# A change to a kernel

A Trainium2 kernel in raw Bass. Each change is traced through the code before it is run; then its result is given, and at the end why.

## The inputs

From the reference program:

~~~python
kernel_name = 'mk_gnn_preln_d2_gnn_r64_96c50f'
~~~

The reference program's inputs, by name, type and shape:

~~~text
x: float32 [50000, 128]
src: int32 [12500]
dst: int32 [12500]
edge_attr_128: float32 [12500, 128]
edge_weight1: float32 [12500, 1]
L0_gnn_W_in: float32 [128, 128]
L0_gnn_b_in: float32 [128]
L0_gnn_Wq: float32 [2, 128, 128]
L0_gnn_bq: float32 [2, 128]
L0_gnn_Wk: float32 [2, 128, 128]
L0_gnn_bk: float32 [2, 128]
L0_gnn_Wv: float32 [2, 128, 128]
L0_gnn_bv: float32 [2, 128]
L0_gnn_We: float32 [2, 1, 128]
L0_gnn_Wskip: float32 [2, 128, 128]
L0_gnn_bskip: float32 [2, 128]
L0_gnn_Wbeta: float32 [2, 384, 1]
L0_gnn_bn_gamma: float32 [2, 128]
L0_gnn_bn_beta: float32 [2, 128]
L1_gnn_u: float32 [64, 128]
L1_gnn_W1a: float32 [256, 256]
L1_gnn_b1a: float32 [256]
L1_gnn_W1b: float32 [256, 128]
L1_gnn_b1b: float32 [128]
L1_gnn_W2a: float32 [384, 256]
L1_gnn_b2a: float32 [256]
L1_gnn_W2b: float32 [256, 128]
L1_gnn_b2b: float32 [128]
~~~

## The kernel

This version passes the check below. Parts that the changes do not touch are left out, as marked.

~~~python
from collections import namedtuple
from contextlib import ExitStack, contextmanager
import concourse.bass as bass
from concourse import mybir
ALU = mybir.AluOpType
# ... lines 6 to 11 stand in the diff
CH = TILE * TILES
NCHUNK, ECHUNK = NODES // CH, EDGES // CH
SPLIT = 112
EPS = 1e-5
BIG = 1.0e37
MAPW = 16
NOWHERE = 1 << 20
AHEAD_CHUNKS = 4
AHEAD = 20
MAP0 = 12
def Group(**named):
    return namedtuple("Group", named)(**named)
def made(k):
    return k + AHEAD + 1
def pipeline(eng, n, unroll, stages, peel=0):
    head = max(lag for lag, _ in stages) + peel
    turns = (n - head) // unroll
    def peeled(t):
        for lag, stage in stages:
            if 0 <= t - lag < n:
                stage(t - lag, (t - lag) % unroll, (t - lag) // unroll)
    for t in range(head):
        peeled(t)
    with eng.Fori(0, turns) as i:
        for s in range(unroll):
            for lag, stage in stages:
                d = head + s - lag
                stage(unroll * i + d, d % unroll, i + d // unroll)
    for t in range(head + unroll * turns, n + head - peel):
        peeled(t)
def unrolled(n, ring, stages):
    for t in range(n + max(lag for lag, _ in stages)):
        for lag, stage in stages:
            if 0 <= t - lag < n:
                stage(t - lag, (t - lag) % ring, (t - lag) // ring)
@contextmanager
def phase(nc, name, also=()):
    sems, begin = [], []
    def sem(n, at=0):
        sems.append(nc.alloc_semaphore(f"{name}_{n}"))
        if at:
            begin.append((sems[-1], at))
        return sems[-1]
    def start(eng):
        for s, at in begin:
            eng.sem_inc(s, at)
    with ExitStack() as ctx:
        yield Group(
# ... lines 60 to 62 left out
            count=lambda n: sem(n),
# ... lines 64 to 97 left out
def norm_aggr(dve, st, mv, stats_seen, aggr_made):
    dve.sem_inc(stats_seen, 1)
    for j in range(st.shape[1]):
        last = dve.bn_aggr(mv[:, j], st[:, j])
    last.then_inc(aggr_made, 1)
def pair_stats(dve, x, st, sem):
    for t in range(0, x.shape[1], 2):
        last = dve.bn_stats(st[:, t:t + 2].rearrange("p t s -> p (t s)"), x[:, t:t + 2].rearrange("p t f -> p f t"))
    last.then_inc(sem, 1)
def norm_bias(dve, nb, mv, rstd, sem):
    dve.scalar_tensor_tensor(out=nb, in0=mv[:, :, 0], scalar=-1.0, in1=rstd, op0=ALU.mult, op1=ALU.mult).then_inc(sem, 1)
def norm_relu(act, xn, x, rstd, nb, sem):
    for j in range(x.shape[1]):
        last = act.activation(xn[:, j], x[:, j], ACT.Relu, bias=nb[:, j:j + 1], scale=rstd[:, j:j + 1])
    last.then_inc(sem, 1)
def to_T(pe, ps, rows, ident, sem):
    for j in range(TILES):
        last = pe.transpose(ps[:, j * TILE:(j + 1) * TILE], rows[:, j], ident[0:TILE, 0:TILE])
    last.then_inc(sem, 1)
def to_rows(pe, ps, t, ident, ordered, sem):
    for j in range(TILES):
        last = pe.transpose(ps[0:TILE, j * D:(j + 1) * D], tile_cols(t, j, ordered), ident[:])
    last.then_inc(sem, 1)
def first_layer_in(nc, a, w, scratch, early, edge):
    U, X, DST, SRC, HALF = 6, 18, 4, 5, TILES // 2
    chunks = NCHUNK + 2 * ECHUNK
    rounds = chunks // U
    with phase(nc, "first", (early.written, early.flagged)) as ph:
        index = ph.sb("index", [TILE, 2, 2, TILES], I32)
        x = ph.sb("x", [TILE, X, TILES, D])
        xn = ph.sb("xn", [TILE, 2, TILES, D])
        st = ph.sb("st", [TILE, 2, U * TILES, 3])
        rstd, nb = (ph.sb(n, [TILE, 2, U * TILES]) for n in ("rstd", "nb"))
        ve, half_bits, guess_bits = ph.sb("ve", [TILE, U * TILES]), ph.sb("half_bits", [TILE, U * TILES], I32), ph.sb("guess_bits", [TILE, U * TILES], I32)
        root, part = ph.sb("root", [TILE, 2, U * TILES]), ph.sb("part", [TILE, 2, U * TILES])
        h0, sig = ph.sb("h0", [128, 2, CH]), ph.sb("sig", [128, 2, CH])
        h1, y = ph.sb("h1", [128, DST, CH]), ph.sb("y", [128, SRC, CH])
        cont, ywn = ph.sb("cont", [128, 2, CH]), ph.sb("ywn", [128, CH])
        beta3, wskipT, gate_x, gate_cols = (ph.sb(n, [128, LAYERS, f]) for n, f in (("beta3", 3), ("wskipT", D), ("gate_x", D), ("gate_cols", 2)))
        ucol, b2a, w2u, ones = (ph.sb(n, [128, f]) for n, f in (("ucol", 1), ("b2a", 2), ("w2u", 256), ("ones", D)))
# ... lines 138 to 143 stand in the diff
        LOADED, LATER, GATE_STEPS = 16 * 9, 16 * 20, 4 * LAYERS + 5
        psT, psW, psX, psZ = ([ph.ps(f"{n}{s}") for s in range(2)] for n in ("psT", "psW", "psX", "psZ"))
        small, gate = psX[1], psZ[1]
        x_loaded = ph.loaded("x_loaded", X)
        index_loaded, flags_loaded = [ph.loaded(f"index_loaded{e}_", 2) for e in range(2)], ph.loaded("flags_loaded", 2)
        xd_stored = ph.stored("xd_stored", 2)
        h1_stored, y_stored = ph.stored("h1_stored", DST), ph.stored("y_stored", SRC)
        names = "stats rstd nb xn xn2 xT h0 w_in h1 xz sig y ystats ywn"
        m = Group(**{n: ph.stage(n + "_made") for n in names.split()})
        root_step = ph.count("root_step")
        x_full = lambda k: 32 if k % U < DST else 16 * TILES
        def chunk(k):
            q, r = k % U, k // U
            return (4 * r + q) * CH if q < DST else r * CH
        def h1_of(k):
            q, r = k % U, k // U
            return h1[:, q] if q < DST else (edge.hd if q == DST else edge.hs)[:, r]
        def kept(k, back=0):
            k -= back
            return made(5 * (k // U) + min(k % U, DST))
        with nc.Block() as block:
            @block.sync
            def _(sp):
                ph.start(sp)
                def load(k):
                    if k % U < DST:
                        hold(sp, ph.seen, m.xn, made(k - X))
                        hold(sp, ph.seen, m.xn2, made(k - X))
                        move_rows(sp, flat(x, k % X), rows_of(a["x"], chunk(k)), x_loaded[k % X])
                def load_index(k):
                    r, end = k // U, k % U - DST
                    if end < 0:
                        return
                    if r >= 2:
                        before = k - 2 * U
                        hold(sp, ph.seen, x_loaded[before % X], x_full(k) * (before // X + 1))
                    sp.dma_start(index[:, end, r % 2], index_slot(a["src" if end else "dst"], r * CH)).then_inc(index_loaded[end][r % 2], 16)
                def store_x(k):
                    if k % U == DST:
                        r = k // U
                        hold(sp, ph.seen, x_loaded[k % X], x_full(k) * (k // X + 1))
                        move_rows(sp, rows_of(scratch.xd, r * CH), flat(x, k % X), xd_stored[r % 2])
                def load_flags(k):
                    if k % U == DST:
                        r = k // U
                        if r == 0:
                            sp.wait_ge(early.flagged, 32)
                        hold(sp, ph.seen, m.ywn, made(r - 2))
                        sp.dma_start(cont[:, r % 2], run_row(scratch.ct, chunk(k) + 1)).then_inc(flags_loaded[r % 2], 16)
                def store_h(k):
                    q = k % U
                    if q < DST:
                        hold(sp, ph.seen, m.h1, made(k))
                        sp.dma_start(cols_of(scratch.hT, chunk(k)), h1[:, q]).then_inc(h1_stored[q], 16)
                def store_y(k):
                    q = k % U
                    if q != SRC:
                        hold(sp, ph.seen, m.y, kept(k))
                        sp.dma_start(cols_of(scratch.yT if q < DST else scratch.ywT, chunk(k)), y[:, q]).then_inc(y_stored[q], 16)
                def load_weights(k):
                    if k != DST:
                        return
                    sp.dma_start(w.W_in[:], a["L0_gnn_W_in"]).then_inc(loaded, 16)
                    for l in range(LAYERS):
                        sp.dma_start(w.Wskip[:, l], a["L0_gnn_Wskip"][l]).then_inc(loaded, 16)
                    sp.dma_start(w2u[:], a["L1_gnn_W2a"][256:384]).then_inc(loaded, 16)
                    for l in range(LAYERS):
                        sp.dma_start(w.Wq[:, l], a["L0_gnn_Wq"][l]).then_inc(later_loaded, 16)
                        sp.dma_start(w.Wk[:, l], a["L0_gnn_Wk"][l]).then_inc(later_loaded, 16)
                        sp.dma_start(w.Wv[:, l], a["L0_gnn_Wv"][l]).then_inc(later_loaded, 16)
                    for t, name in ((w.W1a, "W1a"), (w.W1b, "W1b"), (w.W2b, "W2b")):
                        sp.dma_start(t[:], a["L1_gnn_" + name].rearrange("(b k) m -> k b m", k=128)).then_inc(later_loaded, 16)
                    sp.dma_start(w.W2a[:], a["L1_gnn_W2a"][0:256].rearrange("(b k) m -> k b m", k=128)).then_inc(later_loaded, 16)
                def store_tables(k):
                    if k == 2 * U:
                        sp.wait_ge(flags_made, 1)
# ... lines 220 to 225 stand in the diff
                        move_rows(sp, scratch.node_map.rearrange("(p n) w -> p (n w)", p=TILE), ident_map[:].rearrange("p n w -> p (n w)"), early.written)
# ... lines 227 to 232 stand in the diff
                    for stored in sems:
                        sp.wait_ge(stored, 16 + 16 * rounds)
            @block.gpsimd
            def _(pool):
                last_node = pool.to_reg(NODES - 1)
                pool.memset(win[:], -1).then_inc(win_made, 1)
                pool.memset(ones[:], 1.0).then_inc(ones_made, 1)
                pool.memset(w.ident[:], 0.0).then_inc(ones_made, 1)
                pool.memset(w.heads[:], 0.0).then_inc(ones_made, 1)
                pool.memset(w.blocks[:], 0.0).then_inc(ones_made, 1)
                pool.memset(w.power[:], -0.5).then_inc(ones_made, 1)
                pool.memset(w.eps[:], EPS).then_inc(ones_made, 1)
                pool.memset(w.two[:], 2.0).then_inc(ones_made, 1)
                pool.wait_ge(ones_made, 7)
                pool.affine_select(out=w.ident[:], in_=w.ident[:], compare_op=ALU.not_equal, fill=1.0, base=0,
                                   pattern=[[-1, 128]], channel_multiplier=1).then_inc(ones_made, 1)
                def number_nodes(k):
                    if k == 3 * U:
                        pool.iota(ident_map[:], [[1, NODES // TILE], [0, MAPW]], base=0, channel_multiplier=NODES // TILE).then_inc(map_made, 1)
                def fetch(k):
                    r, q = k // U, k % U
                    if q < 2:
                        return
                    end, half = (q - 2) // 2, q % 2
                    to = r * U + DST + end
                    pool.wait_ge(index_loaded[end][r % 2], 16 * (r // 2) + 16)
                    pool.wait_ge(m.xn, made(to - X))
                    pool.wait_ge(m.xn2, made(to - X))
                    if end == 0:
                        pool.wait_ge(xd_stored[r % 2], 32 * (r // 2) + 16)
                    pool.sem_inc(ph.seen, 1)
                    for j in (2 * half, 2 * half + 1):
                        pool.indirect_dma_start(x[:, to % X, j], None, a["x"], bass.IndirectOffsetOnAxis(index[:, end, r % 2, j:j + 1], 0),
                                                bounds_check=last_node, oob_is_err=False).then_inc(x_loaded[to % X], 16)
                steps(chunks, [(0, fetch), (0, number_nodes)])
            @block.vector
            def _(dve):
                n = 0
                def after(ins):
                    nonlocal n
                    n += 1
                    ins.then_inc(root_step, 1)
                    dve.wait_ge(root_step, n)
                def stats(k):
                    q, r = k % U, k // U
                    dve.wait_ge(x_loaded[k % X], x_full(k) * (k // X + 1))
                    dve.wait_ge(m.nb, made(r - 2))
                    pair_stats(dve, x[:, k % X], st[:, r % 2, q * TILES:(q + 1) * TILES], m.stats)
                def make_gates(k):
                    if k != DST - 1:
                        return
                    g = 0
                    def next_gate(ins):
                        nonlocal g
                        g += 1
                        ins.then_inc(gate_step, 1)
                        dve.wait_ge(gate_step, g)
                    dve.wait_ge(loaded, LOADED)
                    dve.wait_ge(ones_made, 8)
                    for l in range(LAYERS):
                        next_gate(dve.tensor_tensor(gate_cols[:, l, 0:1], beta3[:, l, 0:1], beta3[:, l, 2:3], ALU.add))
                        next_gate(dve.tensor_tensor(gate_cols[:, l, 1:2], beta3[:, l, 1:2], beta3[:, l, 2:3], ALU.subtract))
                        next_gate(dve.tensor_scalar(w.gate_out[:, l], ones[:], gate_cols[:, l, 0:1], None, ALU.mult))
                        next_gate(dve.tensor_scalar(gate_x[:, l], ones[:], gate_cols[:, l, 1:2], None, ALU.mult))
                    next_gate(dve.tensor_scalar(w.minus[:], w.ident[:], -1.0, None, ALU.mult))
                    dve.wait_ge(products_made, 1)
                    next_gate(dve.tensor_copy(wskipT[:].rearrange("p l f -> p (l f)"), small[:, 0:LAYERS * D]))
                    for h in range(HEADS):
                        dve.memset(w.heads[h * HD:(h + 1) * HD, h * HD + 31:h * HD + 32], float(HD) ** -0.5)
# ... lines 302 to 307 stand in the diff
                    next_gate(dve.tensor_tensor(w.b2u[:], gate[:, 300:302], b2a[:], ALU.add))
                def make_ends(k):
                    if k == 3 * U:
                        after(dve.tensor_tensor(apart[:], win[:, 1:CH + 1], win[:, 2:CH + 2], ALU.not_equal))
                    elif k == 3 * U + 1:
                        after(dve.scalar_tensor_tensor(out=lifted[:], in0=win[:, 1:CH + 1], scalar=float(-NOWHERE), in1=apart[:], op0=ALU.add, op1=ALU.mult))
                    elif k == 3 * U + 2:
                        dve.tensor_scalar(endi[:], lifted[:], float(NOWHERE), None, ALU.add).then_inc(ends_made, 1)
                def guess_root(k):
                    if k % U != U - 1:
                        return
                    dve.wait_ge(m.stats, made(k))
                    after(dve.tensor_scalar(ve[:], st[:, k // U % 2, :, 2], 1.0 / D, EPS, ALU.mult, ALU.add))
                    after(dve.tensor_scalar(half_bits[:], ve[:].bitcast(I32), 1, None, ALU.logical_shift_right))
                    after(dve.tensor_scalar(guess_bits[:], half_bits[:], -1.0, float(0x5f3759df), ALU.mult, ALU.add))
                def newton(i):
                    def step(k):
                        if k % U != U - 1:
                            return
                        s = k // U % 2
                        guess = root[:, i - 1] if i else guess_bits[:].bitcast(F32)
                        after(dve.tensor_tensor(part[:, 0], ve[:], guess, ALU.mult))
                        after(dve.scalar_tensor_tensor(out=part[:, 1], in0=part[:, 0], scalar=-0.5, in1=guess, op0=ALU.mult, op1=ALU.mult))
                        if i == 2:
                            dve.wait_ge(m.xn, made(k - 2 * U))
                            dve.wait_ge(m.xn2, made(k - 2 * U))
                        after(dve.scalar_tensor_tensor(out=rstd[:, s] if i == 2 else root[:, i], in0=part[:, 1], scalar=1.5, in1=guess,
                                                       op0=ALU.add, op1=ALU.mult))
                        if i == 2:
                            dve.scalar_tensor_tensor(out=nb[:, s], in0=st[:, s, :, 1], scalar=-1.0, in1=rstd[:, s],
                                                     op0=ALU.mult, op1=ALU.mult).then_inc(m.nb, 1)
                    return step
                def make_xn(k):
                    q, s = k % U, k // U % 2
                    dve.wait_ge(m.nb, made(k // U))
                    dve.wait_ge(m.xT, made(k - 2))
                    for j in range(HALF):
                        i = q * TILES + j
                        last = dve.tensor_scalar(xn[:, k % 2, j], x[:, k % X, j], rstd[:, s, i:i + 1], nb[:, s, i:i + 1], ALU.mult, ALU.add)
                    last.then_inc(m.xn2, 1)
# ... lines 348 to 406 left out
            def _(act):
                with nc.allow_non_contiguous_dma(reason="one word a partition"):
# ... lines 409 to 415 left out
                    act.dma_start(win[1:ECHUNK - 1], bass.AP(d.tensor, d.offset + CH - 1, [[CH, ECHUNK - 2], [1, CH + 2]])).then_inc(dst_loaded, 16)
                    act.dma_start(win[0:1, 1:CH + 2], d[0:CH + 1].rearrange("(o e) -> o e", o=1)).then_inc(dst_loaded, 16)
                    act.dma_start(win[ECHUNK - 1:ECHUNK, 0:CH + 1], d[EDGES - CH - 1:EDGES].rearrange("(o e) -> o e", o=1)).then_inc(dst_loaded, 16)
# ... lines 419 to 440 left out
                def make_h1(k):
# ... lines 442 to 446 left out
                    elif k // U == MAP0:
                        act.wait_ge(early.written, 48)
# ... lines 449 to 456 left out
def batch_norm_space(ph):
    return Group(agg=ph.sb("bn_agg", [128, 3, 2]), sq=ph.sb("bn_sq", [128, 3]), tmp=ph.sb("bn_tmp", [128, 8]), rs=ph.sb("bn_rs", [128, 4]),
                 step=ph.count("bn_step"), powered=ph.count("bn_powered"))
BN_STEPS, BN_BEFORE_POWER = 16, 12
def batch_norm_scale(dve, w, l, b):
    n = 0
    ratio = EDGES / NODES
    agg, sq, tmp, rs = b.agg, b.sq, b.tmp, b.rs
    def after(ins):
        nonlocal n
        n += 1
        ins.then_inc(b.step, 1)
        dve.wait_ge(b.step, n)
    after(dve.bn_aggr(agg[:, 0], w.ystats[:]))
    after(dve.bn_aggr(agg[:, 1], w.wends[:]))
    after(dve.bn_aggr(agg[:, 2], w.ends[:]))
    after(dve.tensor_tensor(sq[:], agg[:, :, 0], agg[:, :, 0], ALU.mult))
    after(dve.tensor_tensor(sq[:], sq[:], agg[:, :, 1], ALU.add))
    after(dve.tensor_tensor(tmp[:, 0:1], agg[:, 1, 0:1], agg[:, 2, 0:1], ALU.subtract))
    after(dve.scalar_tensor_tensor(out=tmp[:, 1:2], in0=tmp[:, 0:1], scalar=ratio, in1=agg[:, 0, 0:1], op0=ALU.mult, op1=ALU.add))
    after(dve.tensor_tensor(tmp[:, 2:3], sq[:, 2:3], sq[:, 1:2], ALU.subtract))
    after(dve.scalar_tensor_tensor(out=tmp[:, 3:4], in0=tmp[:, 2:3], scalar=ratio, in1=sq[:, 0:1], op0=ALU.mult, op1=ALU.add))
    after(dve.tensor_tensor(tmp[:, 4:5], tmp[:, 1:2], tmp[:, 1:2], ALU.mult))
    after(dve.tensor_tensor(tmp[:, 5:6], tmp[:, 3:4], tmp[:, 4:5], ALU.subtract))
    after(dve.tensor_scalar(rs[:, 0:1], tmp[:, 5:6], 0.0, EPS, ALU.max, ALU.add))
    dve.wait_ge(b.powered, 1)
    after(dve.tensor_tensor(w.bn[:, 0:1], w.gamma[:, l:l + 1], rs[:, 1:2], ALU.mult))
    after(dve.tensor_scalar(w.bn_neg[:], w.bn[:, 0:1], -1.0, None, ALU.mult))
    after(dve.tensor_tensor(tmp[:, 6:7], tmp[:, 1:2], w.bn[:, 0:1], ALU.mult))
    after(dve.tensor_tensor(w.bn[:, 1:2], w.beta[:, l:l + 1], tmp[:, 6:7], ALU.subtract))
def batch_norm_power(pool, w, b):
    pool.wait_ge(b.step, BN_BEFORE_POWER)
    pool.tensor_tensor(b.rs[:, 1:2], b.rs[:, 0:1], w.power[:, 0:1], ALU.pow).then_inc(b.powered, 1)
def dense_second(nc, a, w, scratch, edge):
    U = 8
    with phase(nc, "second") as ph:
        yin = ph.sb("yin", [128, U, CH])
        hin = ph.sb("hin", [128, U, CH])
        h2 = ph.sb("h2", [128, 4, CH])
        rows = ph.sb("rows", [TILE, 6, TILES, D])
        y = ph.sb("y", [128, 8, CH])
        psR, psE, psXe, psZe = ph.ps("psR"), ph.ps("psE"), ph.ps("psXe"), ph.ps("psZe")
        psX = [ph.ps(f"psX{s}") for s in range(2)]
        psZ = [ph.ps(f"psZ{s}") for s in range(2)]
        y_loaded, h_loaded = ph.loaded("y_loaded", U // 2), ph.loaded("h_loaded", U // 2)
        rows_stored, rows_stored2 = (ph.stored(n, 3) for n in ("rows_stored", "rows_stored2"))
        y_stored = ph.stored("y_stored", 4)
        src, src_row = ph.sb("src", [TILE, NCHUNK], I32), w.src_row.rearrange("p c j -> p (c j)")
# ... lines 505 to 511 stand in the diff
        e_loaded, erows_stored = ph.loaded("e_loaded", 2), ph.stored("erows_stored", 2)
        e = Group(**{n: ph.stage(f"edge_{n}_made") for n in "yb bn bnw hn hw turned rows xz sig yw2 ywn ywstats init".split()})
        at = lambda c: ECHUNK - 1 - c
        def edges(stage, unit=4):
            def step(k, q, r):
                if k % unit == 0:
                    c = k // unit
                    stage(c, c % 2, c // 2)
            return step
        b = batch_norm_space(ph)
        with nc.Block() as block:
            @block.sync
            def _(sp):
                ph.start(sp)
                sp.dma_start(src.rearrange("p (c j) -> p c j", j=TILES), a["src"].rearrange("(c p j) -> p c j", p=TILE, j=TILES)).then_inc(src_loaded, 16)
                def load(t, q, r):
                    hold(sp, ph.seen, m.h2, made(2 * t + 1 - U))
                    sp.dma_start(pair_cols(yin, q), cols_of(scratch.yT, t * 2 * CH, 2 * CH)).then_inc(y_loaded[q], 16)
                    sp.dma_start(pair_cols(hin, q), cols_of(scratch.hT, t * 2 * CH, 2 * CH)).then_inc(h_loaded[q], 16)
                def store_rows(t, q, r):
                    hold(sp, ph.seen, m.rows, made(2 * t + 1))
                    dst, s = pair_rows(scratch.h2, t * 2 * CH), t % 3
                    sp.dma_start(dst[0:SPLIT], pair(rows, s)[0:SPLIT]).then_inc(rows_stored[s], 16)
                    sp.dma_start(dst[SPLIT:TILE], pair(rows, s)[SPLIT:TILE]).then_inc(rows_stored2[s], 16)
                def store_y(t, q, r):
                    hold(sp, ph.seen, m.y, made(2 * t + 1))
                    sp.dma_start(cols_of(scratch.yT, t * 2 * CH, 2 * CH), pair_cols(y, t % 4)).then_inc(y_stored[t % 4], 16)
# ... lines 539 to 545 stand in the diff
                unrolled(NCHUNK // 2, U // 2, [(0, load), (2, edges(load_edges, 2)), (5, store_rows), (6, edges(store_edges, 2)), (6, store_y)])
                for s in range(2):
                    sp.wait_ge(erows_stored[s], 16 + 32 * len(range(s, ECHUNK, 2)))
                for sems in (rows_stored, rows_stored2, y_stored):
                    for q in range(len(sems)):
                        sp.wait_ge(sems[q], 16 + 16 * len(range(q, NCHUNK // 2, len(sems))))
            @block.scalar
            def _(act):
                act.wait_ge(b.step, BN_STEPS)
                def bn(k, q, r):
                    act.wait_ge(y_loaded[q // 2], 16 * r + 16)
                    act.activation(yin[:, q], yin[:, q], ACT.Relu, bias=w.bn[:, 1:2], scale=w.bn[:, 0:1]).then_inc(m.bn, 1)
                def make_rows(k, q, r):
                    act.wait_ge(m.turned, made(k))
                    act.wait_ge(rows_stored[k // 2 % 3], 16 * (k // 6) + 16)
                    act.wait_ge(rows_stored2[k // 2 % 3], 16 * (k // 6) + 16)
                    act.copy(flat(rows, k % 6), psR[0:TILE]).then_inc(m.rows, 1)
                def make_sig(k, q, r):
                    act.wait_ge(m.xz, made(k))
                    act.wait_ge(m.ystats, made(k - 8))
                    act.wait_ge(y_stored[k // 2 % 4], 16 * (k // 8) + 16)
                    act.activation(y[:, k % 8], psZ[q % 2][:, 0:CH], ACT.Sigmoid, bias=w.gate_b[:, 1:2]).then_inc(m.sig, 1)
                def edges_bn(c, s, r):
                    act.wait_ge(e_loaded[s], 32 * r + 32)
                    act.wait_ge(e.yb, made(c))
                    act.wait_ge(e.hn, made(c - 1))
                    act.activation(eact[:], eyb[:, s], ACT.Relu, bias=w.bn[:, 1:2], scale=w.bn[:, 0:1]).then_inc(e.bn, 1)
                    act.activation(eyw[:, s], eyw[:, s], ACT.Relu, bias=w.bn[:, 1:2], scale=w.bn[:, 0:1]).then_inc(e.bnw, 1)
                def edges_sig(c, s, r):
                    act.wait_ge(e.turned, made(c))
                    act.wait_ge(erows_stored[s], 32 * r + 16)
                    act.copy(flat(erows, s), psE[0:TILE]).then_inc(e.rows, 1)
                    act.wait_ge(e.xz, made(c))
                    act.activation(eyw[:, s], psZe[:, 0:CH], ACT.Sigmoid, bias=w.gate_b[:, 1:2]).then_inc(e.sig, 1)
                unrolled(NCHUNK, U, [(3, make_sig), (0, bn), (3, make_rows), (3, edges(edges_bn)), (6, edges(edges_sig))])
            @block.gpsimd
            def _(pool):
                batch_norm_power(pool, w, b)
                last_node = pool.to_reg(NODES - 1)
                def look_up(k, q, r):
# ... lines 586 to 592 left out
            def _(dve):
# ... lines 594 to 613 left out
                def spread(c, s, r):
                    dve.wait_ge(e_loaded[s], 32 * r + 32)
                    dve.wait_ge(e.yb, made(c - 1))
                    dve.wait_ge(e.bn, made(c - 2))
                    dve.tensor_tensor_scan(eyb[:, s, ::-1], econt[:, s, ::-1], yd[:, at(c), ::-1], eyb[:, 1 - s, 0:1],
                                           ALU.mult, ALU.subtract).then_inc(e.yb, 1)
                def edges_h(c, s, r):
                    dve.wait_ge(e.bnw, made(c))
                    dve.tensor_tensor(eyw[:, s], eyw[:, s], hd[:, at(c)], ALU.add).then_inc(e.hw, 1)
                    dve.wait_ge(e.bn, made(c))
                    dve.wait_ge(e.hw, made(c))
                    dve.tensor_tensor(hd[:, at(c)], eact[:], hd[:, at(c)], ALU.add).then_inc(e.hn, 1)
                def edges_y(c, s, r):
                    dve.wait_ge(e.sig, made(c))
                    dve.scalar_tensor_tensor(out=eyw[:, s], in0=psXe[:, 0:CH], scalar=w.bskip[:, 1:2],
                                             in1=eyw[:, s], op0=ALU.add, op1=ALU.mult).then_inc(e.yw2, 1)
                    dve.wait_ge(e.yw2, made(c))
                    dve.scalar_tensor_tensor(out=eyw[:, s], in0=econt[:, s], scalar=-1.0, in1=eyw[:, s], op0=ALU.add, op1=ALU.mult).then_inc(e.ywn, 1)
                    dve.wait_ge(e.ywn, made(c))
                    dve.bn_stats(w.wends[:, c * 6:c * 6 + 6], eyw[:, s]).then_inc(e.ywstats, 1)
                dve.memset(eyb[:, 1, 0:1], 0.0).then_inc(e.init, 1)
# ... lines 635 to 639 left out
            def _(pe):
# ... lines 641 to 648 left out
                def turn_edges(c, s, r):
                    pe.wait_ge(e.hn, made(c))
                    pe.wait_ge(e.rows, made(c - 1))
                    to_rows(pe, psE, hd[:, at(c)], w.ident, True, e.turned)
                    pe.wait_ge(e.hw, made(c))
                    pe.wait_ge(e.yw2, made(c - 1))
                    pe.matmul(psZe[:, 0:CH], w.gate_h[:, 1], eyw[:, s], start=True, stop=True)
                    pe.matmul(psXe[:, 0:CH], w.Wskip[:, 1], eyw[:, s], start=True, stop=True).then_inc(e.xz, 1)
                unrolled(NCHUNK, U, [(2, skip), (2, turn), (5, edges(turn_edges))])
def dense_last(nc, a, w, scratch, out, ahead):
    U = 8
    with phase(nc, "last") as ph:
# ... lines 661 to 685 left out
        e_loaded, e_stored = ph.loaded("e_loaded", 2), ph.stored("e_stored", 2)
        e = Group(**{n: ph.stage(f"edge_{n}_made") for n in "bn h3 turned rows".split()})
        e_col = lambda c: (ECHUNK - 1) * CH - c * CH
# ... lines 689 to 694 left out
        with nc.Block() as block:
            @block.sync
            def _(sp):
# ... lines 698 to 714 left out
                def load_edges(c, s, r):
                    hold(sp, ph.seen, e.rows, made(c - 2))
                    sp.dma_start(eyn[:, s], cols_of(scratch.ydT, e_col(c))).then_inc(e_loaded[s], 16)
                    sp.dma_start(ehd[:, s], cols_of(scratch.hdT, e_col(c))).then_inc(e_loaded[s], 16)
                    move_rows(sp, flat(exd, s), rows_of(scratch.xd, e_col(c)), e_loaded[s])
                def store_edges(c, s, r):
                    hold(sp, ph.seen, e.rows, made(c))
                    move_rows(sp, rows_of(scratch.x1, NODES + (ECHUNK - 1) * CH - c * CH), flat(erows, s), e_stored[s])
                unrolled(NCHUNK // 2, U // 2, [(0, load), (2, edges(load_edges, 2)), (4, store_x1), (6, edges(store_edges, 2)), (9, store_o)])
                for s in range(2):
                    sp.wait_ge(e_stored[s], 16 + 32 * len(range(s, ECHUNK, 2)))
# ... lines 726 to 731 left out
            def _(act):
# ... lines 733 to 753 left out
                def edges_bn(c, s, r):
                    act.wait_ge(e_loaded[s], 64 * r + 64)
# ... lines 756 to 759 left out
            def _(pool):
# ... lines 761 to 770 left out
                for s in range(2):
                    pool.wait_ge(e_stored[s], 16 + 32 * len(range(s, ECHUNK, 2)))
# ... lines 773 to 775 left out
                last_row = pool.to_reg(NODES + EDGES - 1)
# ... lines 777 to 874 left out
def compact_flags(scratch):
    t = scratch.ct[0:1, 0:CH + 1]
    return bass.AP(t.tensor, t.offset, [[CH, ECHUNK], [1, CH + 1]])
def run_row(table, col0):
    return table[0:1, bass.ds(col0, CH)].to_broadcast([128, CH])
def cont_window(scratch, col0):
    return scratch.ct[0:1, col0:col0 + CH + 1].to_broadcast([128, CH + 1])
def attention(nc, a, w, scratch, l, edge):
    U, C = 4, ECHUNK
    EARLY = C if l else 10
    with phase(nc, f"att{l}") as ph:
# ... lines 886 to 907 left out
        win_loaded, made_first = ph.count("win_loaded"), ph.count("made_first")
        idx_loaded, moved = ph.loaded("idx_loaded", U), ph.loaded("moved", U)
        if l == 0:
            idx = ph.sb("idx", [TILE, C, TILES], I32)
            er = ph.sb("er", [TILE, C, TILES, MAPW], I32)
        else:
            rows = ph.sb("rows", [TILE, U, TILES, D])
        hd_stored, yd_stored = ph.count("hd_stored"), ph.count("yd_stored")
        names = "xT hs qk qs kj prod score weight spread v vs pv o xz gated xo sig dx gx y yn ystats"
        m = Group(**{n: ph.stage(n + "_made") for n in names.split()})
        compact, shifted, exps_made = (ph.count(n) for n in ("compact_step", "shifted", "exps_made"))
        counted, rcnt_stored = ph.count("counted"), ph.count("rcnt_stored")
        LAST = C - 1
        with nc.Block() as block:
            @block.sync
            def _(sp):
# ... lines 924 to 927 left out
                def load_index(k):
# ... lines 929 to 931 left out
                    sp.dma_start(idx[:, k], index_slot(scratch.end_index, k * CH)).then_inc(idx_loaded[q], 16)
# ... lines 933 to 963 left out
                if l == 1:
                    sp.wait_ge(counted, 1)
                    sp.dma_start(scratch.rcnt.rearrange("o (c e) -> (o c) e", e=CH), bwd[0:C]).then_inc(rcnt_stored, 16)
# ... lines 967 to 1024 left out
            def _(pool):
                last_row = pool.to_reg(NODES + EDGES - 1 if l else NODES - 1)
# ... lines 1027 to 1074 left out
            def _(dve):
# ... lines 1076 to 1138 left out
                def count(k):
                    nonlocal before
                    if k == 15:
                        after(dve.memset(ex[:], 1.0))
                        after(dve.tensor_tensor_scan(fwd[:], cont[:, 0:CH], ex[:], 0.0, ALU.mult, ALU.add))
                    elif k == 16:
                        before, _ = across(fwd, zsum, through, ALU.add)
                    elif k == 17:
                        after(dve.scalar_tensor_tensor(out=run[:], in0=hflag[:], scalar=before, in1=fwd[:], op0=ALU.mult, op1=ALU.add))
                        dve.reciprocal(bwd[:], run[:]).then_inc(counted, 1)
                before = None
                steps(C, [(0, product), (0, prepare)] + [(0, count)] * l)
# ... lines 1151 to 1208 left out
def edge_last(nc, a, w, scratch, out, ahead):
    U, X = 4, 2 * AHEAD_CHUNKS
    N2 = 2 * TILES
    with phase(nc, "elast", ahead.x_loaded + ahead.moved) as ph:
# ... lines 1213 to 1218 left out
        ends = ph.sb("ends", [TILE, U, TILES], I32)
# ... lines 1220 to 1227 left out
        cont, rcnt = ph.sb("cont", [128, U, CH]), ph.sb("rcnt", [128, U, CH])
# ... lines 1229 to 1241 left out
        with nc.Block() as block:
            @block.sync
            def _(sp):
# ... lines 1245 to 1254 left out
                def load_run(k, q, r):
                    hold(sp, ph.seen, m.mean, made(k - U))
                    sp.dma_start(cont[:, q], run_row(scratch.ct, k * CH)).then_inc(run_loaded[q], 16)
                    sp.dma_start(rcnt[:, q], run_row(scratch.rcnt, k * CH)).then_inc(run_loaded[q], 16)
                def load_ends(k, q, r):
                    if not (isinstance(r, int) and r == 0):
                        hold(sp, ph.seen, placed[q], per * r)
                    sp.dma_start(ends[:, q], index_slot(scratch.end_index, k * CH)).then_inc(ends_loaded[q], 16)
                unrolled(ECHUNK, U, [(0, load), (4, load_attr), (4, load_run), (9, load_ends)])
            @block.gpsimd
            def _(pool):
                last_row = pool.to_reg(NODES + EDGES - 1)
# ... lines 1267 to 1276 left out
                unrolled(ECHUNK, U, [(0, fetch), (12, place)])
                for q in range(U):
                    pool.wait_ge(placed[q], per * len(range(q, ECHUNK, U)))
            @block.vector
            def _(dve):
# ... lines 1282 to 1303 left out
                def total(k, q, r):
# ... lines 1305 to 1311 left out
                    dve.tensor_tensor(from_edge(mean[:, s]), by_row(tot[:, s]), by_row(rcnt[:, q]), ALU.mult).then_inc(m.mean, 1)
# ... lines 1313 to 1322 left out
                unrolled(ECHUNK, U, [(2, bias), (0, stats), (6, output), (3, add_bias), (4, total), (5, half2), (3, half)])
            @block.tensor
            def _(pe):
# ... lines 1326 to 1362 left out
                    pe.wait_ge(m.mean, made(k))
                    pe.wait_ge(m.hid20, made(k - 1))
                    pe.wait_ge(m.hid21, made(k - 1))
                    for h in range(2):
                        pe.matmul(psG[h][:, 0:CH], w.W2a[:, 0, h * 128:(h + 1) * 128], g[:, q, 0], start=True, stop=False)
                        last = pe.matmul(psG[h][:, 0:CH], w.W2a[:, 1, h * 128:(h + 1) * 128], mean[:, q % 2], start=False, stop=True)
                    last.then_inc(m.hidden2, 1)
                unrolled(ECHUNK, U, [(3, turn), (6, output), (4, message), (3, turn_attr), (5, hidden2), (3, hidden)])
            @block.scalar
            def _(act):
                def deviation(k, q, r):
                    act.wait_ge(m.stats, made(k))
                    act.wait_ge(m.rstd, made(k - U))
                    act.activation(sd[:, q], st[:, q, :, 2], ACT.Sqrt, bias=w.eps[0:TILE, 0:1], scale=1.0 / D).then_inc(m.sd, 1)
                def make_xn(k, q, r):
                    act.wait_ge(m.nb, made(k))
                    act.wait_ge(m.xT, made(k - 2))
                    norm_relu(act, xn[:, q % 2], x_of(k), rstd[:, q], nb[:, q], m.xn)
                def make_g(k, q, r):
                    act.wait_ge(m.xT, made(k))
                    act.wait_ge(m.hidden2, made(k - U))
                    act.activation(g[:, q, 0], psT[0][:, 0:CH], ACT.Identity)
                    act.activation(g[:, q, 1], psT[1][:, 0:CH], ACT.Identity).then_inc(m.g, 1)
                def make_msg(k, q, r):
                    act.wait_ge(m.psm, made(k))
                    act.wait_ge(m.tot, made(k - 2))
                    act.activation(by_edge(msg[:, q % 2]), by_tile(psM), ACT.Identity, bias=w.b1b[:, 0:1]).then_inc(m.msg, 1)
                def make_eT(k, q, r):
                    act.wait_ge(m.eaT, made(k))
                    act.wait_ge(m.hidden, made(k - 2))
                    act.activation(eT[:, q % 2], psT[0][:, 0:CH], ACT.Identity).then_inc(m.eT, 1)
                def half(k, q, r):
                    act.wait_ge(m.hidden, made(k))
                    act.wait_ge(m.psm, made(k - 2))
                    act.activation(hid[:, q % 2, 0], psH[0][:, 0:CH], ACT.Relu, bias=w.b1a[:, 0:1]).then_inc(m.hid0, 1)
                def half2(k, q, r):
                    act.wait_ge(m.hidden2, made(k))
                    act.wait_ge(m.o_ps, made(k - 2))
                    act.activation(hid2[:, q % 2, 0], psG[0][:, 0:CH], ACT.Relu, bias=w.b2u[:, 0:1]).then_inc(m.hid20, 1)
                unrolled(ECHUNK, U, [(3, make_g), (2, make_xn), (4, make_msg), (3, make_eT), (5, half2), (3, half), (1, deviation)])
# ... lines 1403 to 1409 stand in the diff
        xd=dram("xd_rows", (EDGES, D)), x1d=dram("x1d_rows", (EDGES, D)),
        hdT=dram("hdT", (128, EDGES)), ydT=dram("ydT", (128, EDGES)),
        ywT=dram("ywT", (128, EDGES)))
    with ExitStack() as ctx:
        sb = lambda n, s, d=F32: ctx.enter_context(nc.sbuf_tensor(n, s, d))
        L = LAYERS
        w = Group(
            W_in=sb("W_in", [128, D]), Wq=sb("Wq", [128, L, D]), Wk=sb("Wk", [128, L, D]), Wv=sb("Wv", [128, L, D]),
            Wskip=sb("Wskip", [128, L, D]), We=sb("We", [1, L, D]), We_col=sb("We_col", [128, L]), gate_h=sb("gate_h", [128, L, D]),
            gate_out=sb("gate_out", [128, L, D]), heads=sb("heads", [128, D + 32]), blocks=sb("blocks", [128, D]), ident=sb("ident", [128, 128]), minus=sb("minus", [128, 128]),
            W1a=sb("W1a", [128, 2, 256]), W1b=sb("W1b", [128, 2, D]), W2a=sb("W2a", [128, 2, 256]),
            W2b=sb("W2b", [128, 2, D]), b_in=sb("b_in", [128, 1]), bq=sb("bq", [128, L]), bk=sb("bk", [128, L]),
            bv=sb("bv", [128, L]), bskip=sb("bskip", [128, L]), gamma=sb("gamma", [128, L]), beta=sb("beta", [128, L]),
            gate_b=sb("gate_b", [128, L]), b1a=sb("b1a", [128, 2]),
            b1b=sb("b1b", [128, 1]), b2u=sb("b2u", [128, 2]), b2b=sb("b2b", [TILE, D]),
            power=sb("power", [128, 2 * TILES]), eps=sb("eps", [128, 2 * TILES]), two=sb("two", [128, 1]),
            ystats=sb("ystats", [128, 6 * NCHUNK]), ends=sb("ends", [128, 6 * ECHUNK]), wends=sb("wends", [128, 6 * ECHUNK]),
            bn=sb("bn", [128, 2]), bn_neg=sb("bn_neg", [128, 1]),
            src_row=sb("src_row", [TILE, ECHUNK, TILES], I32))
        with ExitStack() as resident:
            kept = lambda n, s, d=F32: resident.enter_context(nc.sbuf_tensor(n, s, d))
            edge = Group(hd=kept("hd", [128, ECHUNK, CH]), hs=kept("hs", [128, ECHUNK, CH]))
            map_words = edge.hd[0:TILE, MAP0:ECHUNK].rearrange("p c e -> p (c e)")[:, 0:NODES // TILE * MAPW].bitcast(I32)
            early = Group(ident_map=map_words.rearrange("p (n w) -> p n w", w=MAPW),
                          written=nc.alloc_semaphore("maps_written"), flagged=nc.alloc_semaphore("flags_written"))
            first_layer_in(nc, a, w, scratch, early, edge)
            attention(nc, a, w, scratch, 0, edge)
            dense_second(nc, a, w, scratch, edge)
            attention(nc, a, w, scratch, 1, edge)
        with ExitStack() as both:
            outer = lambda n, s, d=F32: both.enter_context(nc.sbuf_tensor("ahead_" + n, s, d))
            sems = lambda n: [nc.alloc_semaphore(f"ahead_{n}{q}") for q in range(AHEAD_CHUNKS)]
            ahead = Group(x=outer("x", [TILE, AHEAD_CHUNKS, 2 * TILES, D]),
                          x_loaded=sems("x_loaded"), moved=sems("moved"))
            dense_last(nc, a, w, scratch, out, ahead)
            edge_last(nc, a, w, scratch, out, ahead)
_INS = ['x', 'src', 'dst', 'edge_attr_128', 'edge_weight1', 'L0_gnn_W_in', 'L0_gnn_b_in', 'L0_gnn_Wq', 'L0_gnn_bq',
        'L0_gnn_Wk', 'L0_gnn_bk', 'L0_gnn_Wv', 'L0_gnn_bv', 'L0_gnn_We', 'L0_gnn_Wskip', 'L0_gnn_bskip',
        'L0_gnn_Wbeta', 'L0_gnn_bn_gamma', 'L0_gnn_bn_beta', 'L1_gnn_u', 'L1_gnn_W1a', 'L1_gnn_b1a', 'L1_gnn_W1b',
        'L1_gnn_b1b', 'L1_gnn_W2a', 'L1_gnn_b2a', 'L1_gnn_W2b', 'L1_gnn_b2b']
# ... lines 1450 to 1463 left out
~~~

## The check

Each version is built for the chip and then run in the instruction-level simulator with its race detector on. The run must end, and the outputs must be finite and agree with the reference within bounds. A version can fail by a data race, a semaphore race, a deadlock, NaN or inf, wrong values, a read of memory that it has not written, or a refusal by the build. The simulator fills memory that was never written with NaN and refuses most reads of bytes that still belong to an earlier tile.

## Change 1, to the kernel above

~~~diff
--- before.py
+++ after.py
@@ -6,6 +6,7 @@
 ACT = mybir.ActivationFunctionType
 F32 = mybir.dt.float32
 I32 = mybir.dt.int32
+B16 = mybir.dt.bfloat16
 NODES, EDGES, D, HEADS, LAYERS = 50000, 12500, 128, 4, 2
 HD = D // HEADS
 TILE, TILES = 125, 4
@@ -138,6 +139,8 @@
         win = ph.sb("win", [ECHUNK, CH + 2], I32)
         apart, lifted, endi = ph.sb("apart", [ECHUNK, CH]), ph.sb("lifted", [ECHUNK, CH]), ph.sb("endi", [ECHUNK, CH], I32)
         flags, ident_map = ph.sb("flags", [ECHUNK, CH + 1]), early.ident_map
+        flags16 = ph.sb("flags16", [ECHUNK, CH + 1], B16)
+        flags16_stored = ph.count("flags16_stored")
         loaded, later_loaded, dst_loaded = ph.count("loaded"), ph.count("later_loaded"), ph.count("dst_loaded")
         ones_made, win_made, map_made, flags_made = (ph.count(n) for n in ("ones_made", "win_made", "map_made", "flags_made"))
         gate_step, products_made, ends_made = ph.count("gate_step"), ph.count("products_made"), ph.count("ends_made")
@@ -220,6 +223,9 @@
                         sp.dma_start(scratch.ct[0:1, 0:EDGES].rearrange("o (c e) -> (o c) e", e=CH), flags[:, 0:CH]).then_inc(early.flagged, 16)
                         sp.dma_start(scratch.ct[0:1, EDGES:EDGES + 1], flags[ECHUNK - 1:ECHUNK, CH:CH + 1]).then_inc(early.flagged, 16)
                     elif k == 5 * U:
+                        sp.wait_ge(flags_made, 2)
+                        sp.dma_start(scratch.ct16[0:1, 0:EDGES].rearrange("o (c e) -> (o c) e", e=CH), flags16[:, 0:CH]).then_inc(flags16_stored, 16)
+                        sp.dma_start(scratch.ct16[0:1, EDGES:EDGES + 1], flags16[ECHUNK - 1:ECHUNK, CH:CH + 1]).then_inc(flags16_stored, 16)
                         sp.wait_ge(ends_made, 1)
                         sp.dma_start(scratch.end_index.rearrange("(c e) -> c e", e=CH), endi[:]).then_inc(early.written, 16)
                         sp.wait_ge(map_made, 1)
@@ -227,6 +233,7 @@
                 steps(chunks, [(-6, load_index), (0, load), (0, load_weights), (0, store_tables), (3, store_x), (11, load_flags), (17, store_h), (20, store_y)])
                 sp.wait_ge(later_loaded, LATER)
                 sp.wait_ge(early.written, 48)
+                sp.wait_ge(flags16_stored, 32)
                 for s in range(2):
                     sp.wait_ge(xd_stored[s], 16 + 32 * len(range(s, ECHUNK, 2)))
                 for sems in (h1_stored, y_stored):
@@ -302,6 +309,7 @@
                         dve.memset(w.blocks[h * HD:(h + 1) * HD, h * HD:(h + 1) * HD], 1.0)
                     dve.wait_ge(dst_loaded, 48)
                     dve.tensor_tensor(flags[:], win[:, 1:CH + 2], win[:, 0:CH + 1], ALU.is_equal).then_inc(flags_made, 1)
+                    dve.tensor_tensor(flags16[:], win[:, 1:CH + 2], win[:, 0:CH + 1], ALU.is_equal).then_inc(flags_made, 1)
                     dve.wait_ge(products_made, 2)
                     next_gate(dve.tensor_copy(w.gate_h[:].rearrange("p l f -> p (l f)"), gate[:, 0:LAYERS * D]))
                     next_gate(dve.tensor_copy(w.gate_b[:], gate[:, LAYERS * D:LAYERS * D + LAYERS]))
@@ -505,7 +513,8 @@
         si, entry = ph.sb("si", [TILE, U, 1], I32), ph.sb("entry", [TILE, U, MAPW], I32)
         src_loaded, looked_up = ph.count("src_loaded"), ph.loaded("looked_up", U)
         m = Group(**{n: ph.stage(n + "_made") for n in "si row bn h2 turned rows xz sig y ystats".split()})
-        eyw, econt, eyb = (ph.sb(n, [128, 2, CH]) for n in ("eyw", "econt", "eyb"))
+        eyw, eyb = (ph.sb(n, [128, 2, CH]) for n in ("eyw", "eyb"))
+        econt = ph.sb("econt", [128, 2, CH], B16)
         eact = ph.sb("eact", [128, CH])
         hd, yd = edge.hd, edge.hs
         erows = ph.sb("erows", [TILE, 2, TILES, D])
@@ -539,7 +548,7 @@
                 def load_edges(c, s, r):
                     hold(sp, ph.seen, e.ywstats, made(c - 2))
                     sp.dma_start(eyw[:, s], cols_of(scratch.ywT, at(c) * CH)).then_inc(e_loaded[s], 16)
-                    sp.dma_start(econt[:, s], run_row(scratch.ct, at(c) * CH + 1)).then_inc(e_loaded[s], 16)
+                    sp.dma_start(econt[:, s], run_row(scratch.ct16, at(c) * CH + 1)).then_inc(e_loaded[s], 16)
                 def store_edges(c, s, r):
                     hold(sp, ph.seen, e.rows, made(c))
                     move_rows(sp, rows_of(scratch.h2, NODES + at(c) * CH), flat(erows, s), erows_stored[s])
@@ -1403,7 +1412,7 @@
 def program(nc, a, out):
     dram = lambda n, s, d=F32: nc.dram_tensor(n, s, d, kind="Internal").ap()
     scratch = Group(
-        ct=dram("ct", (1, EDGES + 1)), rcnt=dram("rcnt", (1, EDGES)), end_index=dram("end_index", (EDGES,), I32),
+        ct=dram("ct", (1, EDGES + 1)), ct16=dram("ct16", (1, EDGES + 1), B16), rcnt=dram("rcnt", (1, EDGES)), end_index=dram("end_index", (EDGES,), I32),
         node_map=dram("node_map", (NODES, MAPW), I32),
         hT=dram("hT", (128, NODES)), yT=dram("yT", (128, NODES)),
         h2=dram("h2_rows", (NODES + EDGES, D)), x1=dram("x1_rows", (NODES + EDGES, D)),
~~~

### Trace

1. Hunks in order.
 - `B16 = mybir.dt.bfloat16`: a name only.
 - First phase: SBUF `flags16` [25, 501] bf16, and one counter `flags16_stored`.
 - `store_tables` at `k == 5 * U`: a wait for `flags_made` at 2, then two sync-queue DMAs from `flags16` to `scratch.ct16`, each adding 16 to `flags16_stored`.
 - End of the first sync stream: a wait for `flags16_stored` at 32.
 - Vector stream, `make_gates`: a second compare into `flags16`, a second increment of `flags_made`.
 - Second phase: `econt` becomes [128, 2, 500] bf16; `eyw` and `eyb` stay fp32.
 - `load_edges`: the source moves from `ct` to `ct16`.
 - `program`: DRAM tensor `ct16` (1, 12501) bf16.

2. Sizes: CH = 125 * 4 = 500, NCHUNK = 100, ECHUNK = 25. U = 6 and chunks = 150, so `k == 5 * U` is k = 30, a chunk that exists.

3. Does the first phase still fit, with 501 * 2 = 1002 bytes more per partition?
 - Program-wide `w`: the matrices W_in to W2b with heads, blocks, ident and minus give 16000; We_col and the small columns 88; b2b 512; power, eps and two 68; ystats 2400; ends and wends 1200; bn and bn_neg 12; src_row 400. That is 20680.
 - `hd` and `hs`: 100000.
 - Phase: index 64, x 36864, xn 4096, st 576, rstd and nb 384, ve with the bit tensors 288, root and part 384, h0 and sig 8000, h1 8000, y 8000, cont 4000, ywn 2000, beta3 to gate_cols 2088, ucol to ones 1548, win 2008, apart, lifted and endi 6000, flags 2004. That is 86304.
 - Before: 206984. After: 207986. The Trainium skill's SBUF page gives about 208 KiB usable, 212992 bytes. The margin of 5006 bytes leaves room for rounding of about 71 tensors, even at 31 bytes each (2201). It fits. The second phase shrinks by 2000 bytes.

4. Is the new compare legal and ordered? `dve.tensor_tensor(flags16[:], win[:, 1:CH + 2], win[:, 0:CH + 1], ALU.is_equal)` has the shape [25, 501] on all three operands: win has 502 columns, so 1:502 and 0:501 both stay inside. Both inputs begin in partition 0, so the two-quadrant hang does not arise. All operands lie in SBUF. The output is an elementwise 0 or 1, not an accumulation, and both values are exact in bf16. Node ids stay below 50000, so the fp32 compare is exact.

5. Who writes `win` before this read? `dve.wait_ge(dst_loaded, 48)` stands just above the older compare and covers the three window DMAs. The padding comes from `pool.memset(win[:], -1)`, whose ordering with those DMAs is in left-out lines and is unchanged by the diff. Nothing printed writes `win` afterwards; `make_ends` only reads it. The new instruction reads no result of its neighbour, so the in-engine read-after-write hazard does not apply.

6. Can the two increments of `flags_made` confuse the older wait for 1? Both come from the Vector engine, a strict FIFO, first from the fp32 compare and second from the bf16 one. Value 1 therefore means `flags` is complete, and value 2 means `flags16` is too. The first wait is at k = 12, the second at k = 30, both on sync, and no printed line resets the counter in between. A late k = 12 wait that sees 2 passes correctly as well.

7. Could `wait_ge(flags_made, 2)` block the queue? The Vector engine performs both compares at k = 3, before its `products_made` wait at 2. Its other dependencies are those that already had to be met for `flags_made` at 1. Sync at k = 30 has therefore no new cycle. The later chunks depend on the Vector stream having moved far past k = 3 in any case.

8. The stores. The main one views `ct16[0:1, 0:12500]` as 25 rows of 500 and takes `flags16[:, 0:CH]`: 12500 elements on each side, 1000-byte contiguous runs, bf16 to bf16, so the queue's ban on casts is respected. The tail takes partition 24, element 500, byte offset 1000 in the row, to element 12500: one 2-byte element, aligned to its size. Destinations are disjoint, bytes 0..24999 and 25000..25001. Together they cover all 12501 elements. The Trainium skill notes a read-modify-write below 512 bytes as a matter of line rate and gives no minimum that a plain copy must meet.

9. Do these stores land before the second phase reads them? Issue order on sync would prove nothing. The closing `sp.wait_ge(flags16_stored, 32)` requires the full counts of both DMAs, and 32 is reachable only with both complete. The readers are also issued from sync, two phases later, after this wait. `flags16` itself also cannot be freed while being read, by that same line.

10. Loads in the second phase. at(c) = 24 - c. Trip c = 0: s = 0, start 12001, end 12501, exactly the tensor's end. c = 12: start 6001. c = 24: s = 0, start 1, end 501. Every element was stored. `run_row` slices whatever table it is given and broadcasts to [128, 500]; repeating a source is allowed. Source byte offsets are even; `econt[:, 1]` starts at byte 1000. Both ends are bf16.

11. Reuse of `econt`: the load for c holds on `e.ywstats` at made(c - 2). The readers in slot s are `spread(c - 2)` and the last `edges_y` form. The latter signals `e.ywn`, upon which bn_stats waits before giving `ywstats`; `spread` precedes on the same engine and feeds the chain through `e.yb`, `e.bn`, `e.bnw`. Count stays two DMAs of 16 here, so `32 * r + 32` holds: 32 at c = 0, 416 at c = 24.

12. Is the mixed dtype legal to consume? The scan takes bf16 `econt[:, s, ::-1]`, fp32 `yd`, an fp32 initial column and fp32 output, so the recurrence and its result stay fp32. The skill says VectorE computes in FP32 internally and converts stream elements from their dtype. `edges_y` takes `in0=econt[:, s]` with scalar -1.0 and fp32 `in1`, giving exactly -1 or 0 as before. The scan's reversed steps touch the same elements. A builder rule demanding equal input dtypes is stated nowhere in the skill's material; the conversion statement favours acceptance.

13. Other users of the names: `compact_flags`, `cont_window`, `edge_last` and the first-phase `cont` still read fp32 `scratch.ct`, which is still written. Vector lines 594 to 613 of the second phase are left out, so any use of `econt` there is not seen. One more semaphore is added to a phase; the total cannot be formed.

14. Weighing: no ordering, count, range, space or value fault was found. The riskiest new access is the broadcast read of `ct16` at c = 0, which reaches element 12500; it is closed by the tail store together with `sp.wait_ge(flags16_stored, 32)`. The remaining risk is a builder refusal of the bf16 operand in the scan. The forecast is that the version passes with unchanged values.

Verdict before the run: it passes the check (chance of passing: 90 in 100).

### Result

The version passed the check. It also gave the right result on a Trainium2 chip.

## Why change 1 passed

A near version failed with a semaphore race:

~~~text
SemaphoreRace: Activation (I-8209) waits for semaphore $100 maps_written >= 48, which can be met by SP (I-329) (incremented it to 16), SP (I-330) (incremented it to 32), SP (I-332) (incremented it to 48) and also by SP (I-332) (incremented it to 48), SP (I-334) (incremented it to 64), SP (I-335) (incremented it to 80): on hardware the wait may pass after either.
~~~

From that version to this one:

~~~diff
--- before.py
+++ after.py
@@ -141,4 +141,5 @@
         flags, ident_map = ph.sb("flags", [ECHUNK, CH + 1]), early.ident_map
         flags16 = ph.sb("flags16", [ECHUNK, CH + 1], B16)
+        flags16_stored = ph.count("flags16_stored")
         loaded, later_loaded, dst_loaded = ph.count("loaded"), ph.count("later_loaded"), ph.count("dst_loaded")
         ones_made, win_made, map_made, flags_made = (ph.count(n) for n in ("ones_made", "win_made", "map_made", "flags_made"))
@@ -224,6 +225,6 @@
                     elif k == 5 * U:
                         sp.wait_ge(flags_made, 2)
-                        sp.dma_start(scratch.ct16[0:1, 0:EDGES].rearrange("o (c e) -> (o c) e", e=CH), flags16[:, 0:CH]).then_inc(early.written, 16)
-                        sp.dma_start(scratch.ct16[0:1, EDGES:EDGES + 1], flags16[ECHUNK - 1:ECHUNK, CH:CH + 1]).then_inc(early.written, 16)
+                        sp.dma_start(scratch.ct16[0:1, 0:EDGES].rearrange("o (c e) -> (o c) e", e=CH), flags16[:, 0:CH]).then_inc(flags16_stored, 16)
+                        sp.dma_start(scratch.ct16[0:1, EDGES:EDGES + 1], flags16[ECHUNK - 1:ECHUNK, CH:CH + 1]).then_inc(flags16_stored, 16)
                         sp.wait_ge(ends_made, 1)
                         sp.dma_start(scratch.end_index.rearrange("(c e) -> c e", e=CH), endi[:]).then_inc(early.written, 16)
@@ -232,5 +233,6 @@
                 steps(chunks, [(-6, load_index), (0, load), (0, load_weights), (0, store_tables), (3, store_x), (11, load_flags), (17, store_h), (20, store_y)])
                 sp.wait_ge(later_loaded, LATER)
-                sp.wait_ge(early.written, 80)
+                sp.wait_ge(early.written, 48)
+                sp.wait_ge(flags16_stored, 32)
                 for s in range(2):
                     sp.wait_ge(xd_stored[s], 16 + 32 * len(range(s, ECHUNK, 2)))
~~~

The easiest place to break was the shared counter `early.written`. Activation waits `act.wait_ge(early.written, 48)` when `k // U == MAP0`. The figure is the `end_index` store, 16, plus the two `node_map` stores, 32. `ident_map` lies in `edge.hd[0:TILE, MAP0:ECHUNK]`, so the wait likely holds the first `h1` writes there back until those stores have read the map (the write lines are left out).

The near version gave the two `ct16` stores `.then_inc(early.written, 16)` and raised only sync's own wait, to 80. Activation's 48 could then be met by I-329, I-330 and I-332, likely the two `ct16` stores and the `end_index` store, with I-334 and I-335, likely the `node_map` stores, unfinished. The message calls this a semaphore race: the wait may pass after either set.

Here the `ct16` stores increment `flags16_stored`. `early.written` again totals exactly 48, so that value needs all three map DMAs, and `sp.wait_ge(flags16_stored, 32)` separately covers `ct16` before later readers. The deciding rule is in the message, and the DMA page agrees: completion order is not issue order.

The trace in hindsight. The forecast was right. Step 9 traced the full-count wait on `flags16_stored`. No step traced why these stores need their own counter: Activation's wait for 48 on `early.written` is absent from the trace, so the main risk was not closed.

Step 3 is false: "y 8000". `y` is [128, SRC, CH] with SRC = 5, so 10000 bytes. The phase sum is 88304, the totals 208984 before and 209986 after, and the margin about 3,000 rather than "5006". It still exceeds the 2201 needed for rounding.

Step 12 rested on a guess that the builder accepts a bf16 scan operand, and step 13 left open unseen vector lines and the semaphore total; the pass settles these. Step 5's memset ordering rested on left-out lines, and the race detector raised nothing there.

To carry over. When a change adds DMAs beside others that increment a shared semaphore, list every wait on that semaphore on every engine, and check that each waited value can be met only by the DMAs it is meant to cover.
